# A change to a kernel

A Trainium2 kernel in raw Bass. Each change is traced through the code before it is run; then its result is given, and at the end why.

## The inputs

From the reference program:

~~~python
kernel_name = 'mk_sandwich_d1_jaxref_r4_669de5'
~~~

The reference program's inputs, by name, type and shape:

~~~text
L0_attn_x: float32 [1, 4096, 256]
L0_attn_w_qkv: float32 [256, 768]
L0_attn_b_qkv: float32 [768]
L0_attn_w_proj: float32 [256, 256]
L0_attn_b_proj: float32 [256]
L0_ffn_q_proj_w: float32 [128, 256]
L0_ffn_router_w: float32 [48, 128]
L0_ffn_aux_keys: float32 [1024, 128]
L0_ffn_aux_values: float32 [1024, 256]
L0_ffn_reliability_mask: float32 [1024]
L0_ffn_unc_w1: float32 [64, 256]
L0_ffn_unc_b1: float32 [64]
L0_ffn_unc_w2: float32 [1, 64]
L0_ffn_unc_b2: float32 [1]
L0_ffn_gate_w1: float32 []
L0_ffn_gate_bias: float32 []
~~~

## The kernel

This version passes the check below. Parts that the changes do not touch are left out, as marked.

~~~python
from contextlib import ExitStack
import concourse.bass as bass
from concourse import mybir
F32 = mybir.dt.float32
BF16 = mybir.dt.bfloat16
F32R = mybir.dt.float32r
ALU = mybir.AluOpType
ACT = mybir.ActivationFunctionType
AX = mybir.AxisListType
P = 128
CH = 512
EPS = 1e-5
NB = 2
HALF = 64
# ... lines 15 to 18 left out
def sandwich_kernel(nc, x, w_qkv, b_qkv, w_proj, b_proj, q_proj_w, router_w, aux_keys, aux_values,
                    reliability_mask, unc_w1, unc_b1, unc_w2, unc_b2, gate_w1, gate_bias, out):
    _, T, C = x.shape
    H = 16
    D = C // H
    NT = T // P
    NC = T // CH
    TPC = CH // P
    CC = C // P
    BOT = q_proj_w.shape[0]
    RD = router_w.shape[0]
    N = aux_keys.shape[0]
    NV = N // P
    F1 = unc_w1.shape[0]
    SCALE = float(D) ** -0.5
    RSQ = float(RD) ** -0.5
    ROWS = 3 * D
    MROW = 2 * D
    MROWS = 3
    LOADS = 2 * len(SLOT_ROW)
    KG = NT // 2
# ... lines 40 to 46 stand in the diff
    x_t = x[0].rearrange("(t p) c -> p t c", p=P)
    out_t = out[0].rearrange("(t p) c -> p t c", p=P)
    parts_dram = nc.dram_tensor("qk_parts", (2, 2, C, T), F32, kind="Internal").ap()
    with ExitStack() as ctx:
        def sb(name, shape, dt=F32):
            return ctx.enter_context(nc.sbuf_tensor(name, shape, dt))
        def sem(name):
            return ctx.enter_context(nc.semaphore(name))
        ps = ctx.enter_context(nc.psum_tensor("ps", [P, 8, CH], F32))
# ... lines 56 to 62 stand in the diff
        k_stack = sb("k_stack", [P, NB, T], F32R)
        q_raw = nc.alloc_sbuf_tensor_at("q_raw", [P, NB * T], F32, offset=q_at)
        k_raw = nc.alloc_sbuf_tensor_at("k_raw", [P, NB * T], F32, offset=k_at)
        qk_part = nc.alloc_sbuf_tensor_at("qk_part", [P, 4, 2, CH], F32, offset=q_at)
        v_head = sb("v_head", [P, NB, NT, 32])
        aT = sb("aT", [P, CC, CH])
        o_sb = sb("o_sb", [P, CH])
        ident = sb("ident", [P, P])
        ident_bf = sb("ident_bf", [P, P], BF16)
        sel = sb("sel", [P, 2 * (D + 1)])
        stats = sb("stats", [P, TPC, 6])
# ... lines 74 to 80 stand in the diff
        nm_rest = sb("nm_rest", [P, 2, TPC])
        nm_parts = sb("nm_parts", [P, TPC, MROWS], BF16)
        rinv = sb("rinv", [P, TPC, 2])
        lead = sb("lead", [P, 1])
        v_rows = v_all[:, :].rearrange("p (t c) -> p t c", c=C)
        xn = work[:, 0:1024].rearrange("p (t c) -> p t c", t=TPC)
        wqkv = work[:, 2048:3584].rearrange("p (k n) -> p k n", k=CC)
        qk_f32 = k_raw[:, 0:4 * CH].rearrange("p (g t) -> p g t", g=4)
        bv = work[:, 3584:4096].rearrange("p (a c) -> p a c", a=2)
# ... lines 90 to 96 stand in the diff
        hT = work[:, 4096:5120].rearrange("p (k t) -> p k t", k=CC)
        queryT = work[:, 5120:5632]
        rqT = work[:, 5632:6144]
        g1T = work[:, 6144:6656]
        o2 = [work[:, 1024 * b:1024 * (b + 1)].rearrange("p (t c) -> p t c", t=TPC) for b in range(4)]
        res = [work[:, 1024 * (b + 4):1024 * (b + 5)].rearrange("p (t c) -> p t c", t=TPC) for b in range(2)]
        picked_flat = [q_raw[:, 1024 * (b + 2):1024 * (b + 3)] for b in range(2)]
        wts_flat = [k_raw[:, 1024 * b:1024 * (b + 1)] for b in range(2)]
        picked = [v.rearrange("p (a n) -> p a n", a=2) for v in picked_flat]
        wts = [v.rearrange("p (a n) -> p a n", a=2) for v in wts_flat]
        sc_bank = [4, 6]
        values = k_raw[:, 4096:6144].rearrange("p (v c) -> p v c", v=NV)
        rkT = k_raw[:, 6144:7168]
        wproj = k_raw[:, 7168:7680].rearrange("p (k n) -> p k n", k=CC)
        bproj = k_raw[:, 7680:8192].rearrange("p (a c) -> p a c", a=2)
        keys = q_raw[:, 4096:5120].rearrange("p (v c) -> p v c", v=NV)
        keysT = q_raw[:, 5120:6144]
        qpw = q_raw[:, 6144:6400]
        qpT = q_raw[:, 6400:6656].rearrange("p (k n) -> p k n", k=CC)
        routw = q_raw[:, 6656:6784]
        routT = q_raw[:, 6784:6784 + RD]
        u1w = q_raw[:, 6848:7104]
        u1T = q_raw[:, 7104:7232].rearrange("p (k n) -> p k n", k=CC)
        ones = q_raw[:, 7232:7360]
        small = q_raw[:, 7360:7424]
        u1b, u2w, u2b, gw, gb = (small[:, i:i + 1] for i in range(5))
        lvs, lvm, lvr = (small[:, i:i + 1] for i in range(5, 8))
        nbias, wsum, wrec = (small[:, i:i + TPC] for i in range(8, 8 + 3 * TPC, TPC))
        lv, learned, gate, gtmp = (q_raw[:, i:i + NT] for i in range(7424, 7424 + 4 * NT, NT))
# ... lines 126 to 131 stand in the diff
        def agg_tile(n):
            return attn_h[:, :, bass.ds(n, 1), :].rearrange("p h a d -> p (h a) d")
        x_in = [sem(f"x_in{c}") for c in range(3)]
        wqkv_in = sem("wqkv_in")
        w_in = sem("w_in")
        primed = sem("primed")
        consts = sem("consts")
        st_own = sem("st_own")
        st_done = sem("st_done")
        rstd_own = sem("rstd_own")
        rstd_done = sem("rstd_done")
        pool_own = sem("pool_own")
        xn_ready = sem("xn_ready")
        t_ready = sem("t_ready")
# ... lines 146 to 153 left out
        v_evac = sem("v_evac")
# ... lines 155 to 157 left out
        exp_done = sem("exp_done")
        m_ready = sem("m_ready")
        max_used = sem("max_used")
        negmax_ready = sem("negmax_ready")
        nmparts_ready = sem("nmparts_ready")
        vhead_ready = sem("vhead_ready")
        pv_done = sem("pv_done")
        o_evac = sem("o_evac")
        comb_ready = sem("comb_ready")
        rinv_done = sem("rinv_done")
        comb_used = sem("comb_used")
        mrow_ready = sem("mrow_ready")
        mrow_done = sem("mrow_done")
# ... lines 171 to 204 left out
        wT_psum = sem("wT_psum")
        wT_ready = sem("wT_ready")
        agg_psum = sem("agg_psum")
        agg_ready = sem("agg_ready")
        lv_ready = sem("lv_ready")
        lv_own = sem("lv_own")
        lvt_ready = sem("lvt_ready")
        g_own = sem("g_own")
        g_e = sem("g_e")
        g_a = sem("g_a")
        o_own = sem("o_own")
        o_var = sem("o_var")
        o_rs = sem("o_rs")
        o_pow = sem("o_pow")
# ... lines 219 to 225 stand in the diff
                  wT_psum: 2}
        block = ctx.enter_context(nc.Block())
        @block.sync
        def _(sp):
            for c in range(NC):
                sp.dma_start(x_sb[:, TPC * c:TPC * (c + 1), :], x_t[:, TPC * c:TPC * (c + 1), :]).then_inc(x_in[min(c, 2)], 16)
            with sp.Fori(0, NC) as c:
                for g in range(4):
                    sp.wait_ge(split_done, c * 4 + (g + 1 + CREDIT[split_done]))
                    dst = parts_dram[g // 2, :, (g % 2) * P:(g % 2 + 1) * P, bass.ds(c * CH, CH)]
                    sp.dma_start(dst.rearrange("r f t -> f r t"), qk_part[:, g, :, :]).then_inc(parts_out[g], 16)
            for g in range(4):
                sp.wait_ge(parts_out[g], 16 * (NC + 1))
            def load_stack(h, b):
                for row, pq, pk in zip(SLOT_ROW, SLOT_Q, SLOT_K):
                    for stack, qk, part in ((k_stack, 1, pk), (q_stack, 0, pq)):
                        sp.dma_start(stack[row:row + D, b, 0:T].bitcast(F32), parts_dram[qk, part, bass.ds(h * D, D), :]
# ... lines 243 to 245 left out
            with sp.Fori(1, H // NB) as r:
                for u in range(NB):
                    sp.wait_ge(pv_done, r * (NB * PAIRS * KG) + ((u - 1) * PAIRS * KG + CREDIT[pv_done]))
                    load_stack(r * NB + u, 1 - u)
            sp.wait_ge(pv_done, (ITS - PAIRS) * KG + CREDIT[pv_done])
# ... lines 251 to 268 left out
            with sp.Fori(0, NC // 2) as c2:
                for b in range(2):
                    sp.wait_ge(res_ready, c2 * 2 + (b + 1 + CREDIT[res_ready]))
                    sp.dma_start(out_t[:, bass.ds(c2 * (2 * TPC) + b * TPC, TPC), :], res[b]).then_inc(out_done[b], 16)
# ... lines 273 to 275 left out
        def _(pool):
# ... lines 277 to 286 left out
            pool.tensor_copy(ident_bf[:], ident[:]).then_inc(consts, 1)
# ... lines 288 to 302 left out
            with pool.Fori(0, NC) as c:
                x_powers(c)
            pool.memset(sel[:], 0.0).then_inc(consts, 1)
            pool.memset(o_sb[:], 1.0).then_inc(consts, 1)
            pool.memset(v_head[:], 0.0).then_inc(consts, 1)
            pool.wait_ge(consts, 7)
            pool.memset(v_head[:, :, :, D], 1.0).then_inc(consts, 1)
            pool.wait_ge(consts, 8)
            for j in range(4):
                half = sel[:, (j // 2) * (D + 1):(j // 2 + 1) * (D + 1)]
                pool.affine_select(out=half, in_=half, compare_op=ALU.not_equal, fill=1.0, base=-32 * j,
                                   pattern=[[-1, D + 1]], channel_multiplier=1).then_inc(consts, 1)
                pool.wait_ge(consts, 9 + j)
            pool.wait_ge(split_done, 4 * NC + CREDIT[split_done])
            pool.memset(k_stack[MROW:MROW + D, :, :].bitcast(F32), 1.0).then_inc(rows_set, 1)
            for g in range(4):
                pool.wait_ge(parts_out[g], 16 * (NC + 1))
            pool.memset(q_stack[MROW:MROW + D, :, :].bitcast(F32), 0.0).then_inc(rows_set, 1)
            pool.wait_ge(rows_set, 2)
            def copy_v(h, b):
                pool.tensor_copy(v_head[:, b, :, 0:D], v_rows[:, :, bass.ds(h * D, D)]).then_inc(vhead_ready, 1)
            with pool.Fori(0, NC) as c:
                for j in range(2):
                    pool.wait_ge(v_evac, c * 2 + (j + 1 + CREDIT[v_evac]))
                    pair = v_rows[:, bass.ds(c * TPC + 2 * j, 2), :]
# ... lines 328 to 330 left out
            def split_max(mi):
                pool.wait_ge(negmax_ready, mi + 1 + CREDIT[negmax_ready])
                pool.wait_ge(mrow_ready, mi + CREDIT[mrow_ready])
                pool.sem_inc(pool_passed, 1)
                pool.tensor_copy(nm_parts[:, :, 0], negmax[:, :]).then_inc(pool_own, 1)
                pool.wait_ge(pool_own, mi * 4 + 1)
                pool.tensor_tensor(nm_rest[:, 0, :], negmax[:, :], nm_parts[:, :, 0], ALU.subtract).then_inc(pool_own, 1)
                pool.wait_ge(pool_own, mi * 4 + 2)
                pool.sem_inc(pool_passed, 1)
                pool.tensor_copy(nm_parts[:, :, 1], nm_rest[:, 0, :]).then_inc(pool_own, 1)
                pool.wait_ge(pool_own, mi * 4 + 3)
                pool.tensor_tensor(nm_rest[:, 1, :], nm_rest[:, 0, :], nm_parts[:, :, 1], ALU.subtract).then_inc(pool_own, 1)
                pool.wait_ge(pool_own, mi * 4 + 4)
                pool.sem_inc(pool_passed, 1)
                pool.tensor_copy(nm_parts[:, :, 2], nm_rest[:, 1, :]).then_inc(nmparts_ready, 1)
            with pool.Fori(0, AHEAD) as c:
                split_max(c)
            def next_head(h, b):
                pool.wait_ge(pv_done, h * (PAIRS * KG) + CREDIT[pv_done])
                pool.sem_inc(pool_passed, 1)
                copy_v(h + 1, 1 - b)
                with pool.Fori(0, NC) as c:
                    split_max(h * NC + c + AHEAD)
            with pool.Fori(0, H // NB - 1) as r:
                next_head(r * NB, 1)
                next_head(r * NB + 1, 0)
            next_head(H - 2, 1)
            pool.wait_ge(pv_done, (ITS - PAIRS) * KG + CREDIT[pv_done])
            pool.memset(rkT, 0.0).then_inc(w3_init, 1)
            pool.memset(ones, 1.0).then_inc(w3_init, 1)
            with pool.Fori(H * NC - NC + AHEAD, H * NC) as c:
                split_max(c)
            def stage_attn(c):
                pool.wait_ge(aT_psum, c + CREDIT[aT_psum])
                pool.sem_inc(pool_passed, 1)
                for i in range(TPC):
                    last = pool.tensor_copy(stage_a[:, i, :].rearrange("p (h d) -> p h d", h=H),
                                            attn_h[:, :, bass.ds(c * TPC + i, 1), :].rearrange("p h a d -> p (h a) d"))
# ... lines 369 to 373 left out
            pool.wait_ge(comb_used, ITS - PAIRS + 2 + CREDIT[comb_used])
# ... lines 375 to 377 left out
            pool.wait_ge(comb_used, ITS + 1 + CREDIT[comb_used])
# ... lines 379 to 383 left out
            with pool.Fori(1, NC - 2) as c:
# ... lines 385 to 396 left out
            def add_result(c, b, out_count):
# ... lines 398 to 400 left out
                pool.tensor_tensor(res[b % 2], o2[b], x_sb[:, bass.ds(c * TPC, TPC), :], ALU.add).then_inc(res_ready, 1)
            result_powers(0, 0)
            with pool.Fori(0, NC // 4 - 1) as c4:
# ... lines 404 to 412 left out
        def _(act):
            act.wait_ge(primed, 1)
            act.activation(lead[:, :], ident[:, 0:1], ACT.Copy)
            def move_xnT(c):
                act.wait_ge(t_ready, c + 1)
                act.activation(xnT[:, bass.ds(c, 1), :, :].rearrange("p a k t -> p (a k) t"), ps[:, 0:2, :],
                               ACT.Copy).then_inc(xnT_ready, 1)
# ... lines 420 to 429 left out
            with act.Fori(0, NC - 1) as c:
# ... lines 431 to 436 left out
            def copy_xnT(c, b):
                act.wait_ge(v_ready, c * 2 + (CREDIT[v_ready] - 2))
                act.activation(v_src[b], xnT[:, bass.ds(c, 1), :, :].rearrange("p a k t -> p (a k) t"),
                               ACT.Copy).then_inc(vsrc_ready, 1)
            def evacuate_v(c):
                for j in range(2):
                    act.wait_ge(v_ready, c * 2 + (j + 1 + CREDIT[v_ready]))
                    act.activation(v_rows[:, bass.ds(c * TPC + 2 * j, 2), :],
                                   ps[:, 4 + j, :].rearrange("p (a c) -> p a c", a=2), ACT.Copy).then_inc(v_evac, 1)
            copy_xnT(0, 0)
            with act.Fori(0, NC // 2 - 1) as c2:
                for b in range(2):
                    copy_xnT(c2 * 2 + (b + 1), 1 - b)
                    evacuate_v(c2 * 2 + b)
# ... lines 451 to 490 stand in the diff
                attend(h * PAIRS + (PAIRS - 1), (1 - b, 0))
            with act.Fori(0, H // NB - 1) as r:
                attend_head(r * NB, 1)
                attend_head(r * NB + 1, 0)
# ... lines 495 to 501 stand in the diff
                act.wait_ge(agg_psum, n + CREDIT[agg_psum])
                act.activation(wT2, ps[:, 0:2, :], ACT.Copy).then_inc(wT_ready, 1)
            def exponentials(c, i):
                n = c * TPC + i
                act.wait_ge(picked_ready, n + 1)
                act.wait_ge(wT_psum, n - 1 + CREDIT[wT_psum])
                act.activation(wts[i % 2], ps[:, sc_bank[i % 2]:sc_bank[i % 2] + 2, :], ACT.Exp,
                               bias=nbias[:, i:i + 1], scale=RSQ).then_inc(e_ready, 1)
            def stage_block(c):
                act.wait_ge(h_ready, c + 1)
                act.wait_ge(hT_psum, c + CREDIT[hT_psum])
                act.activation(stage_h, v_rows[:, bass.ds(c * TPC, TPC), :], ACT.Copy).then_inc(stage_h_ready, 1)
            def ffn_chunk(c, two_ahead, one_ahead=True):
                act.wait_ge(hT_psum, c + 1 + CREDIT[hT_psum])
                act.activation(hT, ps[:, 0:2, :], ACT.Copy).then_inc(hT_ready, 1)
                act.wait_ge(qy_psum, c + 1)
                act.activation(queryT, ps[:, 4, :], ACT.Copy).then_inc(qy_ready, 1)
                act.wait_ge(rq_psum, c + 1)
                act.activation(rqT[0:RD, :], ps[0:RD, 6, :], ACT.Copy).then_inc(rq_ready, 1)
# ... lines 521 to 532 left out
            with act.Fori(0, NC - 2) as c:
# ... lines 534 to 536 left out
            act.activation(lv, hvar[:, :], ACT.Ln, bias=1.0).then_inc(lv_ready, 1)
            act.wait_ge(g_own, 3)
            act.activation(gtmp, learned, ACT.Exp, scale=-1.0).then_inc(g_e, 1)
            act.wait_ge(g_a, 1)
            act.activation(gtmp, gate, ACT.Exp, scale=-1.0).then_inc(g_e, 1)
            with act.Fori(0, NC // 4) as c4:
                for b in range(4):
                    act.wait_ge(o_rs, c4 * 4 + (b + 1))
                    for i in range(TPC):
                        last = act.activation(o2[b][:, i, :], o2[b][:, i, :], ACT.Identity,
                                              bias=o_shift[:, b, i:i + 1], scale=o_rstd[:, b, i:i + 1])
                    last.then_inc(z_ready, 1)
        @block.vector
        def _(dve):
# ... lines 551 to 560 left out
            def x_tile(c, i):
                return x_sb[:, bass.ds(c * TPC + i, 1), :].rearrange("p a c -> p (a c)")
# ... lines 563 to 577 left out
            dve.wait_ge(x_in[1], 16)
            x_stats(1)
            def x_chunk(c, stats_ahead):
                dve.wait_ge(t_ready, c + 1)
                norm_chunk(c + 1)
                split(c, 0)
                split(c, 1)
                if stats_ahead:
                    dve.wait_ge(x_in[2], 16 * (NC - 2))
                    x_stats(c + 2)
                split(c, 2)
                split(c, 3)
            with dve.Fori(0, NC - 2) as c:
                x_chunk(c, True)
# ... lines 592 to 616 stand in the diff
                        dve.tensor_reduce(negmax[:, :], partial[:, :, :], AX.X, ALU.max,
                                          negate=True).then_inc(negmax_ready, 1)
            def h_tile(c, i):
                return v_rows[:, bass.ds(c * TPC + i, 1), :].rearrange("p a c -> p (a c)")
            def project_out(c):
                for j in range(2):
                    dve.wait_ge(y_psum, c * 2 + (j + 1 + CREDIT[y_psum]))
                    dve.tensor_tensor(v_rows[:, bass.ds(c * TPC + 2 * j, 2), :], ps[:, 2 + j, :].rearrange("p (a c) -> p a c", a=2),
                                      bproj, ALU.add).then_inc(y_evac, 1)
            def projected_stats(c):
                dve.wait_ge(y_evac, c * 2 + (2 + CREDIT[y_evac]))
                tile_stats(lambda i: h_tile(c, i), c * 7, y_own).then_inc(var_ready, 1)
            def add_block(c):
                dve.wait_ge(rs_ready, c * 2 + 1)
# ... lines 631 to 635 left out
                xc = x_sb[:, bass.ds(c * TPC, TPC), :]
                dve.tensor_tensor(xc, xc, v_rows[:, bass.ds(c * TPC, TPC), :], ALU.add).then_inc(y_own, 1)
# ... lines 638 to 646 left out
            def norm_stats(c):
# ... lines 648 to 650 left out
                dve.tensor_copy(hvar[:, bass.ds(c * TPC, TPC)], mv[:, 0:TPC, 1]).then_inc(y_own, 1)
# ... lines 652 to 670 left out
            def keep_agg(c, i):
# ... lines 672 to 674 left out
                dve.tensor_scalar(agg_tile(n), ps[:, 2 + i % 2, 0:C].rearrange("p (h d) -> p h d", h=H),
                                  wrec[:, i:i + 1], None, ALU.mult).then_inc(agg_ready, 1)
            def ffn_chunk(c, ahead):
                take_top(c, 0)
                if ahead:
                    project_out(c + 1)
                weigh(c, 0)
                dve.wait_ge(l_psum, c + 1)
                dve.tensor_copy(learned[:, bass.ds(c * TPC, TPC)], ps[:, 3, 0:TPC]).then_inc(l_ready, 1)
                take_top(c, 1)
                if ahead:
# ... lines 686 to 688 left out
                keep_agg(c, 0)
                if ahead:
                    add_block(c + 1)
                weigh(c, 2)
                take_top(c, 3)
                keep_agg(c, 1)
                if ahead:
                    block_stats(c + 1)
                weigh(c, 3)
                if ahead:
                    norm_block(c + 1)
                keep_agg(c, 2)
                if ahead:
# ... lines 702 to 713 stand in the diff
                (routT, ps[:, 2, 2 * P:2 * P + RD]),
                (u1T, ps[:, 2, 3 * P:4 * P].rearrange("p (k n) -> p k n", k=CC)),
            )):
                if n == 0:
                    dve.wait_ge(w3_t, 1)
                dve.tensor_copy(dst, src).then_inc(w3_e, 1)
            dve.tensor_scalar(rkT[MASKROW:MASKROW + 1, :], rkT[MASKROW:MASKROW + 1, :], float(RD) ** 0.5, None,
# ... lines 721 to 733 stand in the diff
            def step(sem_, n, ins):
                ins.then_inc(sem_, 1)
                dve.wait_ge(sem_, n)
            dve.wait_ge(lv_ready, 1)
            dve.reduce_sum(lvs, lv, axis=AX.X).then_inc(lv_own, 1)
            dve.tensor_scalar(learned, learned, u2b, None, ALU.add).then_inc(g_own, 1)
            dve.wait_ge(lvt_ready, 1)
            dve.tensor_scalar(lvm, ps[:, 2, 0:1], 1.0 / T, 1e-6, ALU.mult, ALU.add).then_inc(g_own, 1)
            dve.wait_ge(g_own, 2)
            dve.reciprocal(lvr, lvm).then_inc(g_own, 1)
            dve.wait_ge(g_own, 3)
            dve.tensor_scalar(lv, lv, lvr, 0.5, ALU.mult, ALU.mult).then_inc(g_own, 1)
            dve.wait_ge(g_e, 1)
# ... lines 747 to 760 left out
            with dve.Fori(0, NC // 4) as c4:
                for b in range(4):
# ... lines 763 to 765 left out
                    for i in range(TPC):
                        n = c * TPC + i
                        last = dve.scalar_tensor_tensor(
                            out=o2[b][:, i, :].rearrange("p (h d) -> p h d", h=H), in0=agg_tile(n),
                            scalar=gate[:, bass.ds(n, 1)], in1=h_tile(c, i).rearrange("p (h d) -> p h d", h=H),
# ... lines 771 to 777 left out
        def _(pe):
# ... lines 779 to 791 left out
            def xnT_block(c, k):
                return xnT[:, bass.ds(c, 1), k, :].rearrange("p a t -> p (a t)")
            def project_v(c, b, j):
                pe.wait_ge(vsrc_ready, c + 1)
                pe.wait_ge(v_evac, c * 2 + (j + 1))
# ... lines 797 to 803 left out
            pe.wait_ge(xn_ready, TPC)
            transpose_chunk(xn, t_ready)
            pe.wait_ge(wqkv_in, 16)
            with pe.Fori(0, NC - 1) as c:
                project_qk(c, 0)
                project_qk(c, 1)
                pe.wait_ge(xn_ready, c * TPC + 2 * TPC)
                transpose_chunk(xn, t_ready)
                project_qk(c, 2)
                project_qk(c, 3)
            for g in range(4):
                project_qk(NC - 1, g)
            with pe.Fori(0, NC // 4) as c2:
# ... lines 817 to 913 stand in the diff
            next_loaded(H - 2, 1, H // NB)
            def transpose_weights():
                pe.wait_ge(w3_in, 16 * W3_LOADS)
                pe.wait_ge(max_used, H * NC * 16 + CREDIT[max_used])
                for v in range(NV):
                    pe.transpose(ps[:, v // 4, P * (v % 4):P * (v % 4 + 1)], keys[:, v, :], ident[:, :])
                for k in range(CC):
                    pe.transpose(ps[:, 2, P * k:P * (k + 1)], qpw[:, P * k:P * (k + 1)], ident[:, :])
                    pe.transpose(ps[:, 2, 3 * P + F1 * k:3 * P + F1 * (k + 1)], u1w[0:F1, P * k:P * (k + 1)],
                                 ident[0:F1, 0:F1])
                pe.transpose(ps[:, 2, 2 * P:2 * P + RD], routw[0:RD, :], ident[0:RD, 0:RD]).then_inc(w3_t, 1)
            def route_keys():
                pe.wait_ge(w3_e, 4)
                for a in range(2):
                    last = pe.matmul(ps[0:RD, a, :], routT, keysT[:, CH * a:CH * (a + 1)], start=True, stop=True)
                last.then_inc(w3_t, 1)
            def attn_transpose(c):
                pe.wait_ge(stage_a_ready, c + 1)
                transpose_chunk(stage_a, aT_psum)
            def project_out(c, j):
                pe.wait_ge(aT_ready, c + 1)
                pe.wait_ge(y_evac, c * 2 + (j + 1))
                for a in range(2):
                    i = 2 * j + a
                    for k in range(CC):
                        last = pe.matmul(ps[:, 2 + j, C * a:C * (a + 1)], aT[:, k, P * i:P * (i + 1)], wproj[:, k, :],
                                         start=(k == 0), stop=(k == CC - 1))
                last.then_inc(y_psum, 1)
# ... lines 942 to 953 stand in the diff
                for a in range(2):
                    last = pe.matmul(ps[:, sc_bank[i % 2] + a, :], rqT[0:MASKROW + 1, P * i:P * (i + 1)],
                                     rkT[0:MASKROW + 1, CH * a:CH * (a + 1)], start=True, stop=True)
                last.then_inc(sc_psum, 1)
            def ffn_chunk(c, one_ahead, two_ahead):
                pe.wait_ge(wT_ready, c * TPC + CREDIT[wT_ready])
                pe.wait_ge(stage_h_ready, c + 1)
                transpose_chunk(stage_h, hT_psum)
                pe.wait_ge(agg_ready, c * TPC + CREDIT[agg_ready])
                if one_ahead:
                    project_out(c + 1, 0)
                pe.wait_ge(hT_ready, c + 1)
                pe.wait_ge(e_ready, c * TPC + CREDIT[e_ready])
# ... lines 967 to 976 left out
                if one_ahead:
                    project_out(c + 1, 1)
# ... lines 979 to 985 left out
                if two_ahead:
                    attn_transpose(c + 2)
# ... lines 988 to 1009 left out
            with pe.Fori(0, NC - 2) as c:
# ... lines 1011 to 1014 left out
            pe.wait_ge(agg_ready, NT + CREDIT[agg_ready])
# ... lines 1016 to 1019 left out
def kernel(**inputs):
# ... lines 1021 to 1025 left out
    for name in INPUTS:
        a = np.ascontiguousarray(inputs[name])
        arrays[name] = a
        args.append(nc.dram_tensor(name, a.shape, mybir.dt.from_np(a.dtype), kind="ExternalInput").ap())
    shape = arrays["L0_attn_x"].shape
    args.append(nc.dram_tensor("out", shape, F32, kind="ExternalOutput").ap())
# ... lines 1032 to 1034 left out
~~~

## The check

Each version is built for the chip and then run in the instruction-level simulator with its race detector on. The run must end, and the outputs must be finite and agree with the reference within bounds. A version can fail by a data race, a semaphore race, a deadlock, NaN or inf, wrong values, a read of memory that it has not written, or a refusal by the build. The simulator fills memory that was never written with NaN and refuses most reads of bytes that still belong to an earlier tile.

## Change 1, to the kernel above

~~~diff
--- before.py
+++ after.py
@@ -40,7 +40,25 @@
     AHEAD = 2
     PAIRS = NC // 2
     ITS = H * PAIRS
-    LEAD = 6
+    LEAD = 8
+    DEPTH = 4
+    LAG = 2
+    PVH = CH // 2
+    SRING = 3
+    S_BANK = [4, 5, 6]
+    O_BANK = 7
+    ROW_UNITS = (7, 14)
+    COMB_UNIT = 4
+    COMB_AFTER = LEAD + 2 * COMB_UNIT + 1
+    ring = []
+    for g in range(KG):
+        ring += [("score", 4 * g + i) for i in range(4)]
+        if g in ROW_UNITS:
+            ring.append(("row", ROW_UNITS.index(g)))
+    RING = len(ring)
+    score_at = [ring.index(("score", n)) for n in range(4 * KG)]
+    row_at = [ring.index(("row", n)) for n in range(2)]
+    assert RING % SRING == 0 and LEAD % 2 == 0
     W3_LOADS = 14
     MASKROW = 64
     assert D == 16 and H % NB == 0 and C == 256 and T == 4096 and BOT == P and RD <= MASKROW and N == 1024
@@ -56,7 +74,7 @@
         x_sb = sb("x_sb", [P, NT, C])
         v_all = sb("v_all", [P, NT * C])
         attn = sb("attn", [P, NC * TPC * C + 8 * D])
-        work = sb("work", [P, 6656])
+        work = sb("work", [P, DEPTH * 4 * CH])
         q_at = nc.sbuf_base
         q_stack = sb("q_stack", [P, NB, T], F32R)
         k_at = nc.sbuf_base
@@ -74,7 +92,6 @@
         mv = sb("mv", [P, TPC, 2])
         rstd = sb("rstd", [P, TPC])
         veps = sb("veps", [P, TPC])
-        hvar = sb("hvar", [P, NT])
         minus_half = sb("minus_half", [P, TPC])
         partial = sb("partial", [P, TPC, 4])
         negmax = sb("negmax", [P, TPC])
@@ -90,7 +107,7 @@
         bqk = work[:, 4096:4100]
         xnT = attn[:, 0:NC * CC * CH].rearrange("p (c k t) -> p c k t", c=NC, k=CC)
         v_src = [work[:, 1024 * b:1024 * (b + 1)].rearrange("p (k t) -> p k t", k=CC) for b in range(2)]
-        probs = work[:, 0:2 * 4 * CH].rearrange("p (r j t) -> p r j t", r=2, j=4)
+        probs = work[:, 0:DEPTH * 4 * CH].rearrange("p (r j t) -> p r j t", r=DEPTH, j=4)
         v_head_flat = v_head[:, :, :, :].rearrange("p b t d -> p (b t d)")
         stage_a = v_head_flat[:, 1024:2048].rearrange("p (t c) -> p t c", t=TPC)
         stage_h = work[:, 3072:4096].rearrange("p (t c) -> p t c", t=TPC)
@@ -126,6 +143,7 @@
         top8 = q_raw[:, 7552:7584].rearrange("p (i e) -> p i e", i=TPC)
         o_mv = q_raw[:, 7584:7616].rearrange("p (b t s) -> p b t s", b=4, s=2)
         o_rstd, o_nmean, o_shift = (q_raw[:, i:i + 16].rearrange("p (b t) -> p b t", b=4) for i in range(7616, 7664, 16))
+        hvar = q_raw[:, 7664:7664 + NT]
         wT = q_raw[:, 0:1024].rearrange("p (v t) -> p v t", v=NV)
         wT2 = q_raw[:, 0:1024].rearrange("p (a n) -> p a n", a=2)
         attn_h = attn[:, 8 * D:].rearrange("p (h t d) -> p h t d", h=H, t=NT)
@@ -219,7 +237,7 @@
         z_ready = sem("z_ready")
         res_ready = sem("res_ready")
         out_done = [sem("out_done0"), sem("out_done1")]
-        CREDIT = {exp_done: 2, max_used: 2, pv_done: 4, o_evac: 1, comb_used: 1, nmparts_ready: 1, negmax_ready: 1,
+        CREDIT = {exp_done: SRING, max_used: 2, pv_done: 4, o_evac: 1, comb_used: 1, nmparts_ready: 1, negmax_ready: 1,
                   res_ready: 4, mrow_ready: 1, mrow_done: 1, y_psum: 1,
                   f_ready: 8, split_done: 4, v_evac: 2, v_ready: 4, aT_psum: 1, hT_psum: 1, y_evac: 2, e_ready: 2, wT_ready: 1,
                   agg_ready: 2, l_ready: 1, agg_psum: 1,
@@ -451,40 +469,43 @@
             copy_xnT(NC - 1, 1)
             evacuate_v(NC - 2)
             evacuate_v(NC - 1)
-            def move_max_row(b, c, n):
+            def move_max_row(b, c, n, m):
                 act.wait_ge(mrow_ready, n + 1 + CREDIT[mrow_ready])
-                act.activation(q_stack[MROW:MROW + MROWS, b, bass.ds(c * CH, CH)], ps[0:MROWS, 7, :],
+                bank = S_BANK[(row_at[m] if n is not m else m - 2) % SRING]
+                act.activation(q_stack[MROW:MROW + MROWS, b, bass.ds(c * CH, CH)], ps[0:MROWS, bank, :],
                                ACT.Copy).then_inc(mrow_done, 1)
             def exponential(g, i, it):
                 if i == 0:
-                    act.wait_ge(pv_done, it * KG + (g - 1 + CREDIT[pv_done]))
+                    act.wait_ge(pv_done, it * KG + (g + 1 - DEPTH + CREDIT[pv_done]))
                 act.wait_ge(s_ready, it * (4 * KG) + (4 * g + i + 1))
-                act.activation(probs[:, g % 2, i, :], ps[:, 4 + i % 2, :], ACT.Exp, scale=SCALE).then_inc(exp_done, 1)
+                bank = S_BANK[score_at[4 * g + i] % SRING]
+                act.activation(probs[:, g % DEPTH, i, :], ps[:, bank, :], ACT.Exp, scale=SCALE).then_inc(exp_done, 1)
             def move_aT(c):
                 act.wait_ge(aT_psum, c + 1 + CREDIT[aT_psum])
                 act.wait_ge(y_psum, c * 2 + CREDIT[y_psum])
                 act.activation(aT[:, :, :], ps[:, 0:2, :], ACT.Copy).then_inc(aT_ready, 1)
             def attend(it, next_row, move_after={}):
-                for g in range(KG):
+                for g in range(LAG, KG):
                     for i in range(4):
-                        if g in (8, KG - 1) and i == 2 and next_row:
-                            odd = g // (KG - 1)
-                            move_max_row(next_row[0], next_row[1] + odd, it * 2 + (2 + odd))
-                        if g or i >= 2:
-                            exponential(g, i, it)
+                        exponential(g, i, it)
+                    if g in ROW_UNITS and next_row:
+                        m = ROW_UNITS.index(g)
+                        move_max_row(next_row[0], next_row[1] + m, it * 2 + (2 + m), m)
                     if g in move_after:
                         move_aT(move_after[g])
                 if next_row:
-                    exponential(0, 0, it + 1)
-                    exponential(0, 1, it + 1)
+                    for g in range(LAG):
+                        for i in range(4):
+                            exponential(g, i, it + 1)
                 act.wait_ge(pv_done, it * KG + (KG + CREDIT[pv_done]))
                 act.wait_ge(comb_ready, it + 1)
-                act.activation(o_sb[:, :], ps[:, 6, :], ACT.Copy).then_inc(o_evac, 1)
+                act.activation(o_sb[:, :], ps[:, O_BANK, :], ACT.Copy).then_inc(o_evac, 1)
             act.wait_ge(rows_set, 2)
-            move_max_row(1, 0, 0)
-            move_max_row(1, 1, 1)
-            exponential(0, 0, 0)
-            exponential(0, 1, 0)
+            move_max_row(1, 0, 0, 0)
+            move_max_row(1, 1, 1, 1)
+            for g in range(LAG):
+                for i in range(4):
+                    exponential(g, i, 0)
             def attend_head(h, b):
                 with act.Fori(0, PAIRS - 1) as j:
                     attend(h * PAIRS + j, (b, j * 2 + 2))
@@ -495,7 +516,7 @@
             attend_head(H - 2, 1)
             with act.Fori(0, PAIRS - 1) as j:
                 attend(j + (H - 1) * PAIRS, (0, j * 2 + 2))
-            attend(ITS - 1, None, {5: 0, 12: 1})
+            attend(ITS - 1, None, {8: 0, KG - 1: 1})
             def move_wT(c, i):
                 n = c * TPC + i
                 act.wait_ge(wT_psum, n + 1 + CREDIT[wT_psum])
@@ -592,25 +613,26 @@
             x_chunk(NC - 2, False)
             for g in range(4):
                 split(NC - 1, g)
-            def combine_used(it):
-                o = ps[:, 7, 0:64 * TPC].rearrange("p (i e) -> p i e", i=TPC)[:, :, 0:2 * (D + 1)].rearrange(
+            def combine_used(it, bank):
+                o = ps[:, bank, 0:64 * TPC].rearrange("p (i e) -> p i e", i=TPC)[:, :, 0:2 * (D + 1)].rearrange(
                     "p i (a d) -> p i a d", a=2)
                 dve.wait_ge(comb_ready, it + 1)
                 dve.reciprocal(rinv[:, :, :], o[:, :, :, D]).then_inc(rinv_done, 1)
                 dve.wait_ge(rinv_done, it + 1)
-                dve.tensor_tensor(attn[:, bass.ds(it * (8 * D), 8 * D)].rearrange("p (a i d) -> p i a d", a=2, i=TPC),
+                dve.tensor_tensor(attn[:, bass.ds(it * (8 * D), 8 * D)].rearrange("p (a i d) -> p a i d", a=2, i=TPC),
                                   o[:, :, :, 0:D], rinv[:, :, :].unsqueeze(3).to_broadcast([P, TPC, 2, D]),
                                   ALU.mult).then_inc(comb_used, 1)
-            def row_max(first, pieces, it):
+            def row_max(first, pieces, it, turn):
                 for p in pieces:
                     k, mi = p % 16, first + p // 16
+                    slot = (p + turn + (it is not None and p > COMB_AFTER)) % 2
                     if k == 0:
                         dve.wait_ge(negmax_ready, mi + CREDIT[negmax_ready])
                     dve.wait_ge(m_ready, mi * 16 + (k + 1))
-                    dve.tensor_reduce(partial[:, k // 4, k % 4:k % 4 + 1], ps[:, 2 * (k % 2):2 * (k % 2) + 2, :], AX.XY,
+                    dve.tensor_reduce(partial[:, k // 4, k % 4:k % 4 + 1], ps[:, 2 * slot:2 * slot + 2, :], AX.XY,
                                       ALU.max).then_inc(max_used, 1)
-                    if p == LEAD + 3 and it is not None:
-                        combine_used(it)
+                    if p == COMB_AFTER and it is not None:
+                        combine_used(it, 2 * turn)
                     if k == 15:
                         dve.wait_ge(max_used, mi * 16 + (16 + CREDIT[max_used]))
                         dve.wait_ge(nmparts_ready, mi + CREDIT[nmparts_ready])
@@ -702,12 +724,12 @@
                     norm_stats(c + 1)
                 keep_agg(c, 3)
             with dve.Fori(0, AHEAD) as c:
-                row_max(c, range(16), None)
-            row_max(AHEAD, range(LEAD), None)
-            with dve.Fori(0, ITS - 2) as it:
-                row_max(it * 2 + AHEAD, range(LEAD, LEAD + 32), it)
-            row_max((ITS - 2) * 2 + AHEAD, range(LEAD, 32), ITS - 2)
-            combine_used(ITS - 1)
+                row_max(c, range(16), None, 0)
+            row_max(AHEAD, range(LEAD), None, 0)
+            with dve.Fori(0, ITS // 2 - 1) as it2:
+                for turn in range(2):
+                    row_max(it2 * 4 + (2 * turn + AHEAD), range(LEAD, LEAD + 32), it2 * 2 + turn, turn)
+            row_max((ITS - 2) * 2 + AHEAD, range(LEAD, 32), ITS - 2, 0)
             for n, (dst, src) in enumerate((
                 (keysT.rearrange("p (a n) -> p a n", a=2), ps[:, 0:2, :]),
                 (qpT, ps[:, 2, 0:2 * P].rearrange("p (k n) -> p k n", k=CC)),
@@ -721,13 +743,14 @@
                               ALU.mult).then_inc(w3_e, 1)
             dve.wait_ge(w3_t, 2)
             dve.tensor_copy(rkT[0:RD, :].rearrange("p (a n) -> p a n", a=2), ps[0:RD, 0:2, :]).then_inc(w3_e, 1)
+            combine_used(ITS - 1, 3)
             project_out(0)
             projected_stats(0)
             add_block(0)
             block_stats(0)
             norm_block(0)
             norm_stats(0)
-            combine_used(ITS)
+            combine_used(ITS, S_BANK[2])
             with dve.Fori(0, NC - 1) as c:
                 ffn_chunk(c, True)
             ffn_chunk(NC - 1, False)
@@ -817,97 +840,131 @@
                 for b in range(2):
                     for j in range(2):
                         project_v(c2 * 2 + b, b, j)
-            def max_pair(k, mi, b1, c):
-                pe.wait_ge(max_used, mi * 16 + (k + 1))
-                for e in range(2):
-                    last = pe.matmul(ps[:, 2 * (k % 2) + e, :],
-                                     q_stack[HALF:HALF + ROWS, b1, c * CH + (k // 4) * P:c * CH + (k // 4 + 1) * P],
-                                     k_stack[HALF:HALF + ROWS, b1, CH * (2 * (k % 4) + e):CH * (2 * (k % 4) + e + 1)],
-                                     start=True, stop=True)
-                last.then_inc(m_ready, 1)
+            def max_half(k, e, mi, b1, c, slot, since_comb=2):
+                if e == 0:
+                    pe.wait_ge(max_used, mi * 16 + (k + 1 + (since_comb == 0)))
+                last = pe.matmul(ps[:, 2 * slot + e, :],
+                                 q_stack[HALF:HALF + ROWS, b1, c * CH + (k // 4) * P:c * CH + (k // 4 + 1) * P],
+                                 k_stack[HALF:HALF + ROWS, b1, CH * (2 * (k % 4) + e):CH * (2 * (k % 4) + e + 1)],
+                                 start=True, stop=True)
+                if e == 1:
+                    last.then_inc(m_ready, 1)
+            def bank_free(it, at):
+                what, n = ring[at - SRING]
+                if what == "score":
+                    pe.wait_ge(exp_done, it * (4 * KG) + (n + 1 - (4 * KG if at < SRING else 0) + CREDIT[exp_done]))
+                else:
+                    pe.wait_ge(mrow_done, it * 2 + (AHEAD + n + 1 + CREDIT[mrow_done]))
+                return S_BANK[at % SRING]
             def score(g, i, it, b, j):
-                pe.wait_ge(exp_done, it * (4 * KG) + (4 * g + i + 1))
+                if g == 0 and i % 2 == 0:
+                    pe.wait_ge(mrow_done, it * 2 + (i // 2 + 1 + CREDIT[mrow_done]))
+                bank = bank_free(it, score_at[4 * g + i])
                 tile = 2 * g + i % 2
                 at = j * (2 * CH) + (i // 2) * CH
-                pe.matmul(ps[:, 4 + i % 2, :], k_stack[0:HALF, b, P * tile:P * (tile + 1)],
+                pe.matmul(ps[:, bank, :], k_stack[0:HALF, b, P * tile:P * (tile + 1)],
                           q_stack[0:HALF, b, at:at + CH], start=True, stop=True).then_inc(s_ready, 1)
-            def weighted_values(g, it, b):
-                pe.wait_ge(exp_done, it * (4 * KG) + (4 * g + 4 + CREDIT[exp_done]))
-                if g == 0:
-                    pe.wait_ge(o_evac, it + 1)
+            def weighted_values(g, half, it, b):
+                if half == 0:
+                    pe.wait_ge(exp_done, it * (4 * KG) + (4 * g + 4 + CREDIT[exp_done]))
+                    if g == 0:
+                        pe.wait_ge(o_evac, it + 1)
+                cols = slice(PVH * half, PVH * (half + 1))
                 for i in range(4):
-                    last = pe.matmul(ps[32 * i:32 * i + 32, 6, :], v_head[:, b, 2 * g + i % 2, :], probs[:, g % 2, i, :],
-                                     start=(g == 0), stop=(g == KG - 1))
-                last.then_inc(pv_done, 1)
-            def combine(it):
+                    last = pe.matmul(ps[32 * i:32 * i + 32, O_BANK, cols], v_head[:, b, 2 * g + i % 2, :],
+                                     probs[:, g % DEPTH, i, cols], start=(g == 0 and half == 0), stop=(g == KG - 1 and half == 1))
+                if half == 1:
+                    last.then_inc(pv_done, 1)
+            def combine(it, bank):
                 pe.wait_ge(o_evac, it + 1)
                 pe.wait_ge(comb_used, it + 1)
                 for i in range(TPC):
-                    last = pe.matmul(ps[:, 7, 64 * i:64 * i + 2 * (D + 1)], o_sb[:, P * i:P * (i + 1)], sel[:, :],
+                    last = pe.matmul(ps[:, bank, 64 * i:64 * i + 2 * (D + 1)], o_sb[:, P * i:P * (i + 1)], sel[:, :],
                                      start=True, stop=True)
                 last.then_inc(comb_ready, 1)
-            def max_row(n, combined):
+            def max_row(n, bank):
                 pe.wait_ge(nmparts_ready, n + 1 + CREDIT[nmparts_ready])
-                pe.wait_ge(mrow_done, n + CREDIT[mrow_done])
-                pe.wait_ge(comb_used, combined + CREDIT[comb_used])
                 for i in range(TPC):
-                    last = pe.matmul(ps[0:MROWS, 7, P * i:P * (i + 1)], nm_parts[:, i, :], ident_bf[:, :],
+                    last = pe.matmul(ps[0:MROWS, bank, P * i:P * (i + 1)], nm_parts[:, i, :], ident_bf[:, :],
                                      start=True, stop=True)
                 last.then_inc(mrow_ready, 1)
-            def first_scores(it, b, j):
-                pe.wait_ge(mrow_done, it * 2 + (1 + CREDIT[mrow_done]))
-                score(0, 0, it, b, j)
-                score(0, 1, it, b, j)
+            def unit(g, it, b, j, ahead, before):
+                turn = j % 2
+                def max_ahead(e4):
+                    p = LEAD + 2 * g + e4 // 2
+                    if p // 16 < len(ahead):
+                        since_comb = p - COMB_AFTER - 1
+                        if since_comb == 1 and e4 % 2 == 0:
+                            pe.wait_ge(comb_used, it + 1 + CREDIT[comb_used])
+                        max_half(p % 16, e4 % 2, it * 2 + (AHEAD + p // 16), *ahead[p // 16],
+                                 (p + turn + (since_comb >= 0)) % 2, since_comb)
+                score(g, 0, it, b, j)
+                max_ahead(0)
+                score(g, 1, it, b, j)
+                max_ahead(1)
+                if before and g != LAG:
+                    weighted_values(before[0], 0, *before[1:])
+                score(g, 2, it, b, j)
+                max_ahead(2)
+                max_ahead(3)
+                score(g, 3, it, b, j)
+                if before:
+                    if g == LAG:
+                        weighted_values(before[0], 0, *before[1:])
+                    weighted_values(before[0], 1, *before[1:])
             def attend(it, b, j, ahead, following, extra={}):
-                def max_ahead(p):
-                    if p // 16 < len(ahead):
-                        max_pair(p % 16, it * 2 + (AHEAD + p // 16), *ahead[p // 16])
-                for g in range(KG):
-                    if g:
-                        score(g, 0, it, b, j)
-                        max_ahead(LEAD + 2 * g)
-                        score(g, 1, it, b, j)
-                        weighted_values(g - 1, it, b)
-                    else:
-                        pe.wait_ge(mrow_done, it * 2 + (2 + CREDIT[mrow_done]))
-                        max_ahead(LEAD + 2 * g)
-                    score(g, 2, it, b, j)
-                    max_ahead(LEAD + 2 * g + 1)
-                    score(g, 3, it, b, j)
-                    if g == 1:
-                        combine(it)
-                    if g in (7, KG - 2) and following:
-                        max_row(it * 2 + (AHEAD + g // (KG - 2)), it + 1)
+                for g in range(LAG, KG):
+                    unit(g, it, b, j, ahead, (g - LAG, it, b))
+                    if g == COMB_UNIT:
+                        if ahead:
+                            pe.wait_ge(max_used, it * 32 + (AHEAD * 16 + COMB_AFTER + CREDIT[max_used]))
+                        combine(it, 2 * (j % 2) if ahead else 3)
+                    if g in ROW_UNITS and following:
+                        m = ROW_UNITS.index(g)
+                        max_row(it * 2 + (AHEAD + m), bank_free(it, row_at[m]))
                     if g in extra:
                         extra[g]()
-                if following:
-                    first_scores(it + 1, *following)
-                weighted_values(KG - 1, it, b)
-            def attend_head(h, b):
+                for g in range(LAG):
+                    if following:
+                        unit(g, it + 1, *following, (KG - LAG + g, it, b))
+                    else:
+                        for half in range(2):
+                            weighted_values(KG - LAG + g, half, it, b)
+            def chunks_ahead(b, j, last=False):
+                chunks = [(b, c) for c in range(2 * j + 2, min(2 * j + 5, NC))]
+                if not last:
+                    chunks += [(1 - b, c) for c in range(3 - len(chunks))]
+                return chunks
+            def attend_head(h, b, last=False):
                 first = h * PAIRS
                 pe.wait_ge(vhead_ready, h + 1)
                 pe.sem_inc(pe_passed, 1)
                 for j in range(PAIRS - 2):
-                    attend(first + j, b, j, [(b, j * 2 + c) for c in (2, 3, 4)], (b, j + 1))
+                    attend(first + j, b, j, chunks_ahead(b, j), (b, j + 1, chunks_ahead(b, j + 1, last)))
                 return first
             def next_loaded(h, b, n):
                 first = attend_head(h, b)
                 pe.wait_ge(stack_in[1 - b], n * (16 * LOADS))
-                attend(first + (PAIRS - 2), b, PAIRS - 2, [(b, NC - 2), (b, NC - 1), (1 - b, 0)], (b, PAIRS - 1))
-                attend(first + (PAIRS - 1), b, PAIRS - 1, [(1 - b, 0), (1 - b, 1), (1 - b, 2)], (1 - b, 0))
+                attend(first + (PAIRS - 2), b, PAIRS - 2, chunks_ahead(b, PAIRS - 2),
+                       (b, PAIRS - 1, chunks_ahead(b, PAIRS - 1)))
+                attend(first + (PAIRS - 1), b, PAIRS - 1, chunks_ahead(b, PAIRS - 1), (1 - b, 0, chunks_ahead(1 - b, 0)))
             pe.wait_ge(stack_in[1], 16 * LOADS)
             for c in range(AHEAD):
                 for k in range(16):
-                    max_pair(k, c, 1, c)
+                    for e in range(2):
+                        max_half(k, e, c, 1, c, k % 2)
                     if k % 4 == 1:
                         project_v(c * 2 + (NC // 2 + k // 8), k // 8, k // 4 % 2)
-            max_row(0, 0)
+            pe.wait_ge(v_evac, 2 * NC + CREDIT[v_evac])
+            max_row(0, S_BANK[-2 % SRING])
             for k in range(LEAD):
-                max_pair(k, AHEAD, 1, AHEAD)
-            max_row(1, 0)
+                for e in range(2):
+                    max_half(k, e, AHEAD, 1, AHEAD, k % 2)
+            max_row(1, S_BANK[-1 % SRING])
             pe.wait_ge(vhead_ready, 1)
             pe.wait_ge(rows_set, 2)
-            first_scores(0, 1, 0)
+            for g in range(LAG):
+                unit(g, 0, 1, 0, chunks_ahead(1, 0), None)
             with pe.Fori(0, H // NB - 1) as r:
                 next_loaded(r * NB, 1, r + 1)
                 next_loaded(r * NB + 1, 0, r + 2)
@@ -942,12 +999,12 @@
             def first_transpose():
                 pe.wait_ge(w3_e, 6)
                 attn_transpose(0)
-            attend_head(H - 1, 0)
-            attend(ITS - 2, 0, PAIRS - 2, [(0, NC - 2), (0, NC - 1)], (0, PAIRS - 1))
+            attend_head(H - 1, 0, True)
+            attend(ITS - 2, 0, PAIRS - 2, chunks_ahead(0, PAIRS - 2, True), (0, PAIRS - 1, []))
             attend(ITS - 1, 0, PAIRS - 1, [], None,
-                   {1: transpose_weights, 3: route_keys, 5: first_transpose, 7: lambda: project_out(0, 0),
-                    8: lambda: project_out(0, 1), 12: lambda: attn_transpose(1)})
-            combine(ITS)
+                   {2: transpose_weights, 4: route_keys, 6: first_transpose, 10: lambda: project_out(0, 0),
+                    11: lambda: project_out(0, 1), 13: lambda: attn_transpose(1)})
+            combine(ITS, S_BANK[2])
             def lookup_scores(c, i):
                 n = c * TPC + i
                 pe.wait_ge(e_ready, n - 1 + CREDIT[e_ready])
~~~

### Trace

1. Inventory in diff order.
- Constants: LEAD 6 to 8, DEPTH 4, LAG 2, a three-bank score ring (4, 5, 6), O_BANK 7, and two "row" slots in the ring.
- `work` 6656 to 8192 columns; `hvar` moves into `q_raw`; `probs` gets four slots.
- `CREDIT[exp_done]` 2 to 3.
- ScalarE: `move_max_row`, `exponential`, `attend`, `o_sb` from bank 7.
- VectorE: `combine_used` takes a bank and its output view changes; `row_max` takes a turn; the loops are regrouped.
- TensorE: `max_half`, `bank_free`, `score`, halved `weighted_values`, `combine`, `max_row`, `unit`, `attend`, and the tail calls.

2. Sizes. D=16, C=256 and T=4096 give H=16, NT=32, NC=8, TPC=4, KG=16, PAIRS=4, ITS=64. SBUF growth is 1536*4 bytes less 128 for `hvar`, about 6 KiB. `hvar` occupies `q_raw` 7664..7695 of 8192, after `o_shift`, which ends at 7664. No overlap appears there.

3. The ring: scores 0..31 take positions 0..31, row 0 takes 32, scores 32..59 take 33..60, row 1 takes 61, scores 60..63 take 62..65. RING=66 is divisible by 3, so positions keep their banks between iterations. Row 0 has bank `S_BANK[2]`=6 and row 1 has `S_BANK[1]`=5.

4. Do the initial rows agree between engines? TensorE uses `S_BANK[-2 % SRING]`=5 and `S_BANK[-1 % SRING]`=6. ScalarE calls `move_max_row(1, 0, 0, 0)`, where `n is not m` is false, so m-2 selects 5, then 6 for the second. Score 0 waits for `mrow_done` 2 and score 2 for 3, before banks 5 and 6 are reused. Closed by `pe.wait_ge(mrow_done, it * 2 + (i // 2 + 1 + CREDIT[mrow_done]))`.

5. Score reuse, first trip: position 0 has ring[-3]=score 61, wait 61+1-64+3=1, covered by credit 3. Position 3 follows score 0 and waits for 0+1+3=4, one real exponential. In the middle, it=10, position 20 waits for 640+17+1+3, score 17 read. Each wait names the previous reader of its bank.

6. The accumulator halves: half 0 at g=0 has `start=True` and half 1 has `start=False`. The Trainium skill's PSUM page says the first clears the written-bits of the whole bank in its quadrant, so half 1 finds clear bits and overwrites disjoint columns. Each i is its own quadrant. This is sound.

7. `probs` slots: group g waits for `pv_done` it*16+g+1-4+4, so group g-4 has been consumed before its slot is refilled. At g=4 that is one real completion. TensorE consumes group g-2 in unit g, so ScalarE may run two groups ahead without starving.

8. Combine bank: COMB_AFTER=8+8+1=17. For turn 0, p=16 uses banks 0-1 and p=17 banks 2-3. TensorE waits for `max_used` it*32+32+17+2, so p=16 has been reduced, then writes bank 0. p=18 moves to banks 2-3 with the wait raised by one; p=19 waits for `comb_used` before banks 0-1. VectorE does p=17, then `combine_used(it, 2 * turn)`. The order is consistent and no cycle appears here.

9. The output view in `combine_used`: the new `rearrange("p (a i d) -> p a i d", a=2, i=TPC)` is [128,2,4,16], while `o[:, :, :, 0:D]` and the broadcast `rinv` are [128,4,2,16]. Counts agree at 128 per partition, but axes differ. Streamed element by element, output tile 1 (a=0, i=1) receives source i=0, a=1, which belongs to tile 4. Thus the attention rows are permuted: at least wrong finite values. A builder that compares shapes would refuse it; the Trainium skill does not say whether it does.

10. Row reuse: position 35 (score 34: g=8, i=2) follows position 32, a "row". `bank_free` executes `pe.wait_ge(mrow_done, it * 2 + (AHEAD + n + 1 + CREDIT[mrow_done]))`. At it=0 this is 0+2+0+1+1=4: initial credit 1 plus rows 0, 1 and 2. ScalarE issues row 2 after its group 7, before it needs group 8's scores, so it is reachable. At it=31 the wait is 66, row 64, also issued in that trip.

11. Is the last trip, it=63, supplied? The call is `attend(ITS - 1, 0, PAIRS - 1, [], None, ...)`, so `if g in ROW_UNITS and following:` issues no `max_row`. Yet `unit` still calls `score`, which still calls `bank_free`. Position 35 waits for 126+2+0+1+1=130.

12. The supply of `mrow_done`: the credit gives 1. `move_max_row` runs for n=0 and 1, then n=it*2+2 and it*2+3 for it=0..62, the last being 127. That is 128 increments, so the value ends at 129. ScalarE's last call is `attend(ITS - 1, None, {8: 0, KG - 1: 1})`, and `if g in ROW_UNITS and next_row:` is false. The splits end likewise at `pool.Fori(H * NC - NC + AHEAD, H * NC)`, index 127. The credit increments themselves stand on omitted lines; the former waits on this semaphore peaked at 126+2+1=129, consistent with one credit.

13. What follows: TensorE stops at score 34 of trip 63, wanting 130 against 129. ScalarE performs exponentials up to score 33 and stops at `s_ready` for the next. No printed path then raises `mrow_done`. Position 64 would want 131 for the same reason. This stall does not depend on timing.

14. The tail after it, briefly: `combine(63, 3)` at unit 4 precedes `route_keys`, and VectorE reads bank 3 after its `w3_t` 2 wait, so that part is reachable before the stall. `project_out` at units 10 and 11 and `combine(ITS, S_BANK[2])` come after unit 8 on TensorE's in-order stream and are not reached.

15. Ranking. The wait for 130 on `mrow_done`, which ends at 129, stops the last attention trip on every schedule. The permuted `combine_used` store would give wrong values, but the outputs are never completed; a shape refusal at build is the alternative that the printed lines cannot settle. The forecast is a hang, with a build refusal as the main rival.

Verdict before the run: it deadlocks (chance of passing: 3 in 100).

### Result

The version deadlocked.

~~~text
DeadlockException: Deadlock detected!
simulate(): machine quiescent with 44 timeline(s) still parked — deadlock:
  core 0 I-13286: parked on SemWait { wait: SyncWait { sync_type: semaphore, id: 142, ant_name: Some("mrow_done"), wait_mode: sem_ge_imm, wait_value: Some(130), wait_reg: None }, receive_overhead_ns: 29 }
  core 0 I-13910: parked on SemWait { wait: SyncWait { sync_type: semaphore, id: 192, ant_name: Some("res_ready"), wait_mode: sem_ge_reg, wait_value: None, wait_reg: Some("SP_tmp_234") }, receive_overhead_ns: 0 }
  core 0 I-3377: parked on SemWait { wait: SyncWait { sync_type: semaphore, id: 129, ant_name: Some("s_ready"), wait_mode: sem_ge_imm, wait_value: Some(4067), wait_reg: None }, receive_overhead_ns: 8 }
[cut]
~~~

## Trying a fix

Steps 11 to 13 found this. I-13286 is the wait for `mrow_done` 130 at ring position 35 of trip 63. The repair can name the reader that really used that bank last: score 29 there, and score 57 at position 64, which would want 131.

~~~diff
--- before.py
+++ after.py
@@ -620,5 +620,5 @@
                 dve.reciprocal(rinv[:, :, :], o[:, :, :, D]).then_inc(rinv_done, 1)
                 dve.wait_ge(rinv_done, it + 1)
-                dve.tensor_tensor(attn[:, bass.ds(it * (8 * D), 8 * D)].rearrange("p (a i d) -> p a i d", a=2, i=TPC),
+                dve.tensor_tensor(attn[:, bass.ds(it * (8 * D), 8 * D)].rearrange("p (a i d) -> p i a d", a=2, i=TPC),
                                   o[:, :, :, 0:D], rinv[:, :, :].unsqueeze(3).to_broadcast([P, TPC, 2, D]),
                                   ALU.mult).then_inc(comb_used, 1)
@@ -852,4 +852,6 @@
             def bank_free(it, at):
                 what, n = ring[at - SRING]
+                if what == "row" and isinstance(it, int) and it == ITS - 1:
+                    what, n = ring[at - 2 * SRING]
                 if what == "score":
                     pe.wait_ge(exp_done, it * (4 * KG) + (n + 1 - (4 * KG if at < SRING else 0) + CREDIT[exp_done]))
@@ -1004,6 +1006,8 @@
             attend(ITS - 1, 0, PAIRS - 1, [], None,
                    {2: transpose_weights, 4: route_keys, 6: first_transpose, 10: lambda: project_out(0, 0),
-                    11: lambda: project_out(0, 1), 13: lambda: attn_transpose(1)})
+                    11: lambda: (pe.wait_ge(comb_used, ITS + CREDIT[comb_used]), project_out(0, 1)),
+                    13: lambda: attn_transpose(1)})
             combine(ITS, S_BANK[2])
+            pe.wait_ge(comb_used, ITS + 1 + CREDIT[comb_used])
             def lookup_scores(c, i):
                 n = c * TPC + i
~~~

The last trip now waits only for exponentials that ScalarE issues. The output view of step 9 is restored. Two waits, for `comb_used` 65 and 66, keep banks 3 and 6 until VectorE has read them; 65 increments plus the credit supply both. Risks are a left-out dependency that turns the second wait into a cycle, and a left-out early write to `rqT`, which now shares columns with `probs`. Passing is more likely than not. Chance of passing: 68 in 100.

The patched version passed the check.

The pass confirms the diagnosis; the version was not run on a chip. Stepping to `ring[at - 2 * SRING]` cures the fault. The `comb_used` 66 wait keeps later TensorE writes to bank 6 behind VectorE's `combine_used(ITS, S_BANK[2])`. Whether another wait already gives that order rests on left-out lines. No hunk was tested alone. "waits only for exponentials" is false: `if g == 0 and i % 2 == 0:` still waits for `mrow_done` 128 and 129.

## Why change 1 failed

The rule, which comes from the code, is that a wait's target must not exceed the credit plus all the increments that can be made before that wait passes. Where a trip skips a kind of work, the bank's wait must rest on work that does run and that puts the bank's last reader first. The same semaphore target would hang a chip.

The earlier kernel gave rows bank 7, apart from the score banks, so ordinary score reuse waited on exponentials alone.

The trace in hindsight. Steps 11 and 12 decided it, and both hold; 13 predicted where ScalarE would park.

The first run reached the simulator, so the permuted store of step 9 was not refused by the build. Whether it gives the wrong values that the step expects was never compared, because the run hung; the patched version restores "p i a d". Step 12 took the credit increment from left-out lines, and the message fits it.

Step 14 left one thing untested: `project_out(0, 1)` writes bank 3, where `combine(63, 3)` put its result, and no printed wait puts VectorE's `combine_used(ITS - 1, 3)` first. The patched version adds that wait; a race without it is likely but was not run. The risk that the forecast saw in `rqT` did not show as a failure.

To carry over. When ring slots are shared by a second kind of work that the last trip skips, recompute that trip's reuse waits against the credit plus the increments that can still come before each wait passes. Check also that each reused bank's wait puts the last reader that actually ran before the new write.
